# A change to a kernel

A Trainium2 kernel in raw Bass. Each change is traced through the code before it is run; then its result is given, and at the end why.

## The inputs

From the reference program:

~~~python
kernel_name = 'mk_dlrm_tower_d1_rec_r8_a0dd41'
~~~

The reference program's inputs, by name, type and shape:

~~~text
r_dense_t: float32 [2048, 256]
ids: int32 [2048, 26]
tbl_0: float32 [1000, 64]
tbl_1: float32 [1000, 64]
tbl_2: float32 [1250, 64]
tbl_3: float32 [1000, 64]
tbl_4: float32 [1250, 64]
tbl_5: float32 [125000, 64]
tbl_6: float32 [1250, 64]
tbl_7: float32 [1000, 64]
tbl_8: float32 [12500, 64]
tbl_9: float32 [1250, 64]
tbl_10: float32 [1000, 64]
tbl_11: float32 [1250, 64]
tbl_12: float32 [125000, 64]
tbl_13: float32 [1000, 64]
tbl_14: float32 [1000, 64]
tbl_15: float32 [1250, 64]
tbl_16: float32 [12500, 64]
tbl_17: float32 [125000, 64]
tbl_18: float32 [1000, 64]
tbl_19: float32 [12500, 64]
tbl_20: float32 [1250, 64]
tbl_21: float32 [1000, 64]
tbl_22: float32 [1000, 64]
tbl_23: float32 [1250, 64]
tbl_24: float32 [1000, 64]
tbl_25: float32 [1250, 64]
W_top1: float32 [768, 512]
b_top1: float32 [512]
W_top2: float32 [512, 256]
b_top2: float32 [256]
W_top3: float32 [256, 1]
L0_rec_Wd: float32 [128, 256]
L0_rec_gd: float32 [128]
L0_rec_bd: float32 [128]
L0_rec_Ws: float32 [128, 64]
L0_rec_gs: float32 [128]
L0_rec_bs: float32 [128]
L0_rec_Wsi: float32 [32, 26]
L0_rec_gsi: float32 [32]
L0_rec_bsi: float32 [32]
L0_rec_Wl: float32 [512, 528]
L0_rec_gl: float32 [512]
L0_rec_bl: float32 [512]
~~~

## The kernel

This version passes the check below. Parts that the changes do not touch are left out, as marked.

~~~python
from contextlib import ExitStack
import concourse.bass as bass
from concourse import mybir
F32 = mybir.dt.float32
I32 = mybir.dt.int32
F32R = mybir.dt.float32r
ALU = mybir.AluOpType
ACT = mybir.ActivationFunctionType
AX_X = mybir.AxisListType.X
P = 128
BATCH = 2048
N_TABLES = 26
D_SPARSE = 64
D_DENSE = 256
E = 128
PROJ = 32
MAXD = 512
DIMS_IN_USE = 384
TOP1 = 512
TOP2 = 256
EPS = 1e-5
TILES = BATCH // P
QUAD = 4
GROUPS = P // QUAD
CHUNKS = 8
GPC = GROUPS // CHUNKS
SLOTS = GPC * QUAD
ROWS = QUAD * N_TABLES
MIX_K = ROWS + 1
BLOCKS = P * N_TABLES // P // 2
ZCOLS = PROJ + 2
EXTRA = 66
CONST_ROW = 64
ZK = DIMS_IN_USE // P
DK = D_DENSE // P
BATCHES = [(0, 4), (4, 7), (7, 10), (10, 13)]
FIRST_PAIR, LAST_PAIR = 0, TILES // 2 - 1
PAIR_Q = 8
PAIR_CHUNKS = 5
PAIR_PARTS = [(0, 16, 0, 0, 0), (16, 16, 0, 1, 0), (8, 16, 8, 2, 0), (24, 8, 8, 3, 0), (24, 8, 24, 3, 64),
              (16, 16, 16, 4, 0)]
ZQ = PAIR_CHUNKS + 1
PAIR_PARTS.append((0, PROJ, PROJ, PAIR_CHUNKS, 0))
ZS_PARTS = [(0, 3), (3, ZQ)]
ZS_DMAS = [QUAD * sum(lo <= cc < hi for _, _, _, cc, _ in PAIR_PARTS) for lo, hi in ZS_PARTS]
WL_STEPS = {6: (0, 1), 7: (2,), 0: (3, 4, 5)}
def at_least(count):
    return max(count, 0) if isinstance(count, int) else count
def columns():
    at, where = 0, {}
    for name, n in (("gp", PAIR_CHUNKS), ("bp", PAIR_CHUNKS), ("gq", PAIR_CHUNKS), ("bq", PAIR_CHUNKS), ("share", PAIR_CHUNKS), ("gd", 1), ("bd", 1), ("gl", ZK), ("bl", ZK),
                    ("b1", TOP1 // P), ("b2", TOP2 // P), ("w3", TOP2 // P), ("gx", 1), ("bx", 1), ("one", 1)):
        where[name] = (at, at + n)
        at += n
    return where, at
def dlrm_tower(nc, rows, ids, row_offsets, dense, ws, mix, bs_row, gs_rows, wd, wl_pairs, wl_x, pick_p, pick_q, ident,
               cols, w1, w2, y):
    where, n_cols = columns()
    with ExitStack() as ctx:
        def sb(name, shape, dt=F32):
            return ctx.enter_context(nc.sbuf_tensor(name, shape, dt))
        def bank(name):
            return ctx.enter_context(nc.psum_tensor(name, [P, 512], F32))
        def sem(name):
            return ctx.enter_context(nc.semaphore(name))
        col = sb("col_sb", [P, n_cols])
        ident_sb = sb("ident_sb", [P, P])
# ... lines 68 to 78 left out
        wd_sb = sb("wd_sb", [P, DK, E])
# ... lines 80 to 92 left out
        w1_sb = sb("w1_sb", [P, ZK + DK, TOP1])
        w2_sb = sb("w2_sb", [P, TOP1 // P, TOP2])
        ones = sb("ones_sb", [P, 1])
        zero_one = sb("zero_one", [P, 2])
# ... lines 97 to 101 left out
        gate_dve = sb("gate_dve", [1, 1])
# ... lines 103 to 115 left out
        zs = [sb(f"zs{b}", [P, ZQ, P]) for b in range(2)]
        dense_x = [sb(f"dense_x{b}", [P, DK, P]) for b in range(2)]
        x_stats = sb("x_stats", [P, 6])
        x_mv = sb("x_mv", [P, 2])
        x_sd = sb("x_sd", [P, 1])
        x_r = sb("x_r", [P, 1])
        xn = sb("xn_sb", [P, E])
        x_t = [sb(f"x_t{b}", [P, P]) for b in range(2)]
        o_stats = sb("o_stats", [P, 6])
        o_mv = sb("o_mv", [P, 2])
        o_sd = sb("o_sd", [P, 1])
        o_r = sb("o_r", [P, 1])
        zn = sb("zn_sb", [P, DIMS_IN_USE])
        zs_hi = sb("zs_hi", [P, ZQ, P], F32R)
        zs_lo = sb("zs_lo", [P, ZQ, P], F32R)
        top_in = sb("top_in", [P, ZK + DK, P])
        h1 = sb("h1_sb", [P, TOP1 // P, P])
        h2 = sb("h2_sb", [P, TOP2 // P, P])
        y_rows = sb("y_rows", [1, TILES, P])
        p_emb = bank("p_emb")
        p_y0 = [bank(f"p_y0_{b}") for b in range(2)]
        p_y1 = [bank(f"p_y1_{b}") for b in range(2)]
        p_z = bank("p_z")
        p_out = bank("p_out")
        p_mlp = bank("p_mlp")
        def c(name, i=0, p0=0, p1=P):
            return col[p0:p1, where[name][0] + i:where[name][0] + i + 1]
        weights_in = sem("weights_in")
        late_weights_in = sem("late_weights_in")
        top_weights_in = sem("top_weights_in")
# ... lines 146 to 170 left out
        dense_m_in = sem("dense_m_in")
        x_mm = sem("x_mm")
        x_sd_ready = sem("x_sd_ready")
        x_step = sem("x_step")
        xn_ready = sem("xn_ready")
        xt_tp = sem("xt_tp")
        x_ready = sem("x_ready")
        sx_mm = sem("sx_mm")
        sx_ready = sem("sx_ready")
        out_mm = sem("out_mm")
        o_step = sem("o_step")
        o_sd_ready = sem("o_sd_ready")
        zn_ready = sem("zn_ready")
        z_tp = sem("z_tp")
        z_t_ready = sem("z_t_ready")
        top1_mm = sem("top1_mm")
        zs_hi_ready = sem("zs_hi_ready")
        zs_lo_ready = sem("zs_lo_ready")
        h1_ready = sem("h1_ready")
        top2_mm = sem("top2_mm")
        h2_ready = sem("h2_ready")
        top3_mm = sem("top3_mm")
        y_ready = sem("y_ready")
# ... lines 194 to 198 left out
        mix_sum_ready = sem("mix_sum_ready")
# ... lines 200 to 203 left out
        wl_extra_ready = sem("wl_extra_ready")
        wl_hi_ready = sem("wl_hi_ready")
        wl_lo_ready = sem("wl_lo_ready")
        SMALL_LOADS, LATE_LOADS, TOP_LOADS = 9, 4, 2
        block = ctx.enter_context(nc.Block())
        def tile_no(it, b):
            return it * 2 + b
        def exists(t):
            return 0 <= t < TILES if isinstance(t, int) else True
        def is_chunk(s):
            return 0 <= s < TILES * CHUNKS if isinstance(s, int) else True
        def walk(engine, pair):
            pair(FIRST_PAIR)
            with engine.Fori(FIRST_PAIR + 1, LAST_PAIR) as it:
                pair(it)
            pair(LAST_PAIR)
            pair(LAST_PAIR + 1)
        @block.sync
        def _(sp):
            for b in range(2):
                sp.dma_start(ids_raw[:, b, :], ids[b]).then_inc(ids_in[b], 16)
            sp.dma_start(offs[:], row_offsets).then_inc(weights_in, 16)
            sp.dma_start(ws_sb[:], ws).then_inc(weights_in, 16)
            sp.dma_start(ident_sb[:], ident).then_inc(weights_in, 16)
            sp.dma_start(mix_sb[0:ROWS], mix).then_inc(weights_in, 16)
            sp.dma_start(wd_sb[:], wd).then_inc(weights_in, 16)
            sp.dma_start(dense_x[0][:], dense[0]).then_inc(dense_x_in[0], 16)
            sp.dma_start(col[:], cols).then_inc(weights_in, 16)
            sp.dma_start(gs_sb[:], gs_rows).then_inc(weights_in, 16)
            for b in range(2):
                sp.dma_start(y0s[b][ROWS:MIX_K], bs_row).then_inc(weights_in, 16)
            sp.dma_start(pick_p_sb[:], pick_p).then_inc(late_weights_in, 16)
            sp.dma_start(pick_q_sb[:], pick_q).then_inc(late_weights_in, 16)
            sp.dma_start(wlx_raw[:], wl_x).then_inc(late_weights_in, 16)
            sp.dma_start(wl_raw[:], wl_pairs).then_inc(late_weights_in, 16)
            sp.dma_start(w1_sb[:], w1).then_inc(top_weights_in, 16)
            sp.dma_start(w2_sb[:], w2).then_inc(top_weights_in, 16)
            sp.wait_ge(mix_sum_ready, 1)
            sp.dma_start(mix_sb[ROWS:MIX_K], mix_sum[:].rearrange("o (j p) -> o j p", j=QUAD)).then_inc(mix_sum_in, 16)
            def tile(it, b):
                t = tile_no(it, b)
                if exists(t - 2):
                    sp.wait_ge(top1_mm, at_least((t - 2) * 2))
                    sp.dma_start(top_in[:, ZK:ZK + DK, :], dense[t - 2]).then_inc(dense_m_in, 16)
                if exists(t + 1):
                    sp.wait_ge(x_mm, at_least(t))
                    sp.dma_start(dense_x[1 - b][:], dense[t + 1]).then_inc(dense_x_in[1 - b], 16)
                if exists(t + 2):
                    sp.wait_ge(idx_ready, at_least(t + 1))
                    sp.dma_start(ids_raw[:, b, :], ids[t + 2]).then_inc(ids_in[b], 16)
                if exists(t - 1):
                    sp.wait_ge(zt_ready, at_least(t * CHUNKS))
                    for p0, n_p, q0, cc, row in PAIR_PARTS:
                        n_q = PAIR_Q if cc < PAIR_CHUNKS else 2
                        part = 0 if cc < ZS_PARTS[0][1] else 1
                        for j in range(QUAD):
                            sp.dma_start(zs[1 - b][row:row + n_p * n_q, cc, 32 * j:32 * j + 32],
                                         zt[1 - b][32 * j + p0:32 * j + p0 + n_p, q0:q0 + n_q, :]
                                         ).then_inc(zs_in[1 - b][part], 16)
            def pair(it):
                for b in range(2):
                    tile(it, b)
            walk(sp, pair)
            sp.wait_ge(y_ready, TILES)
            sp.dma_start(y, y_rows[:]).then_inc(y_out, 16)
            sp.wait_ge(y_out, 16)
        @block.gpsimd
        def _(pool):
            def tile(it, b):
                t = tile_no(it, b)
                if not exists(t):
                    return
                pool.wait_ge(constants_set, 1)
                pool.wait_ge(idx_ready, at_least(t + 1))
                pool.wait_ge(gate_passed, at_least(t))
                nc.gpsimd.tensor_tensor(gate[:, 1:2], gate[:, 0:1], gate[:, 0:1], ALU.add).then_inc(gate_passed, 1)
                for i in range(BLOCKS):
                    for h in range(2):
                        blk = h * BLOCKS + i
                        nc.gpsimd.indirect_dma_start(
                            emb[b][:, i, h, :], None, rows,
                            bass.IndirectOffsetOnAxis(ap=idx[:, b, blk:blk + 1], axis=0),
                        ).then_inc(rows_in[b][i], 16)
            def pair(it):
                for b in range(2):
                    tile(it, b)
            walk(pool, pair)
        @block.tensor
        def _(pe):
# ... lines 293 to 299 left out
                last.then_inc(emb_tp, 1)
            def x_matmul(t, b):
                pe.wait_ge(dense_x_in[b], at_least((t - b) * 8 + 16))
                pe.wait_ge(y_ready, at_least(t - 2))
                for kc in range(DK):
                    last = nc.tensor.matmul(p_mlp[:, 0:E], dense_x[b][:, kc, :], wd_sb[:, kc, :],
                                            start=kc == 0, stop=kc == DK - 1)
                last.then_inc(x_mm, 1)
            def fold_matmul():
                pe.wait_ge(late_weights_in, 16 * LATE_LOADS)
                pe.wait_ge(fold_ready, 1)
                for cc in range(PAIR_CHUNKS):
                    nc.tensor.matmul(p_out[0:EXTRA, :], fold_z[:, cc, :], wl_raw[:, cc, :], start=cc == 0, stop=False)
                nc.tensor.matmul(p_out[0:EXTRA, :], fold_x[:], wlx_raw[:], start=False, stop=True).then_inc(fold_mm, 1)
            def wl_matmul(t, k):
                if k == 6:
                    pe.wait_ge(zs_lo_ready, at_least(2 * t + 1))
                    pe.wait_ge(zn_ready, at_least(t))
                    pe.wait_ge(wl_lo_ready, 1)
                if k == 0:
                    pe.wait_ge(zs_lo_ready, at_least(2 * t + 2))
                for cc in WL_STEPS[k]:
                    n = P if cc < PAIR_CHUNKS else EXTRA
                    for z, w in ((zs_hi, wl_hi), (zs_hi, wl_lo), (zs_lo, wl_hi)):
                        last = nc.tensor.matmul(p_out[:], z[0:n, cc, :], w[0:n, cc, :],
                                                start=cc == 0 and z is zs_hi and w is wl_hi,
                                                stop=cc == ZQ - 1 and z is zs_lo)
                if k == 0:
                    last.then_inc(out_mm, 1)
            def x_transpose(t):
                pe.wait_ge(xn_ready, at_least(t + 1))
                nc.tensor.transpose(p_mlp[:, 0:P], xn[:], ident_sb[:]).then_inc(xt_tp, 1)
            pe.wait_ge(centred, 2)
            nc.tensor.matmul(p_mlp[0:1, 0:P], ones[0:ROWS, :], mix_sb[0:ROWS].rearrange("r j p -> r (j p)"),
                             start=True, stop=True).then_inc(mix_sum_mm, 1)
            pe.wait_ge(weights_in, 16 * SMALL_LOADS)
            pe.wait_ge(mix_sum_ready, 1)
            x_matmul(0, 0)
            embed_transposes(0, 0, 0)
            pe.wait_ge(mix_sum_in, 16)
            pe.wait_ge(ws_lo_ready, 1)
            def step(it, b, k):
# ... lines 342 to 374 left out
                                                    nbuf[m][:, slot, 0:PROJ], nbuf[m][:, slot, :],
                                                    start=True, stop=True, tile_position=(0, 32 * j))
                    last.then_inc(z_ready, 1)
                if k == 0 and exists(t):
                    x_transpose(t)
                if k == 1 and exists(t):
                    pe.wait_ge(x_ready, at_least(t + 1))
                    nc.tensor.matmul(p_mlp[CONST_ROW:CONST_ROW + 2, 0:P], zero_one[:], x_t[b][:],
                                     start=True, stop=True, tile_position=(0, CONST_ROW)).then_inc(sx_mm, 1)
                if k in (6, 7) and exists(t - 1):
                    wl_matmul(t - 1, k)
                if k == 0 and exists(t - 2):
                    wl_matmul(t - 2, k)
                if k == 2 and exists(t - 2):
                    pe.wait_ge(zn_ready, at_least(t - 1))
                    if exists(t):
                        pe.wait_ge(sx_ready, at_least(t + 1))
                    else:
                        pe.wait_ge(y_ready, at_least(t - 2))
                    for kc in range(ZK):
                        last = nc.tensor.transpose(p_mlp[:, kc * P:(kc + 1) * P], zn[:, kc * P:(kc + 1) * P],
                                                   ident_sb[:])
                    last.then_inc(z_tp, 1)
                if k in (3, 4) and exists(t - 2):
                    if k == 3:
                        pe.wait_ge(z_t_ready, at_least(t - 1))
                        pe.wait_ge(dense_m_in, at_least((t - 1) * 16))
                        pe.wait_ge(top_weights_in, 16 * TOP_LOADS)
                    for mo in range(2 * (k - 3), 2 * (k - 3) + 2):
                        for kc in range(ZK + DK):
                            last = nc.tensor.matmul(p_mlp[:, mo * P:(mo + 1) * P], w1_sb[:, kc, mo * P:(mo + 1) * P],
                                                    top_in[:, kc, :], start=kc == 0, stop=kc == ZK + DK - 1)
                    last.then_inc(top1_mm, 1)
                if k == 5 and exists(t - 2):
                    pe.wait_ge(h1_ready, at_least(t - 1))
                    for mo in range(TOP2 // P):
                        for kc in range(TOP1 // P):
                            last = nc.tensor.matmul(p_mlp[:, mo * P:(mo + 1) * P], w2_sb[:, kc, mo * P:(mo + 1) * P],
                                                    h1[:, kc, :], start=kc == 0, stop=kc == TOP1 // P - 1)
                    last.then_inc(top2_mm, 1)
                if k == 6 and exists(t - 2):
                    pe.wait_ge(h2_ready, at_least(t - 1))
                    for kc in range(TOP2 // P):
                        last = nc.tensor.matmul(p_mlp[0:1, 0:P], c("w3", kc), h2[:, kc, :],
                                                start=kc == 0, stop=kc == TOP2 // P - 1)
                    last.then_inc(top3_mm, 1)
                if k == 7 and exists(t + 1):
                    x_matmul(t + 1, 1 - b)
                if k == 4 and isinstance(t, int) and t == 0:
                    fold_matmul()
            def pair(it):
                for b in range(2):
                    for k in range(CHUNKS):
                        step(it, b, k)
            walk(pe, pair)
        @block.scalar
        def _(act):
            def embed_copy(t, q):
                lo, hi = BATCHES[q]
                act.wait_ge(emb_tp, at_least(t * 4 + q + 1))
                act.wait_ge(y0_ready, at_least((t - 1) * CHUNKS + 2 * q + 3))
                nc.scalar.copy(emb_hi[:, lo * P:hi * P], p_emb[:, 0:(hi - lo) * P]).then_inc(emb_hi_ready, 1)
            def x_root(t):
                act.wait_ge(x_step, at_least(t * 3 + 2))
                nc.scalar.activation(x_sd[:], x_mv[:, 1:2], ACT.Sqrt, bias=eps[:]).then_inc(x_sd_ready, 1)
            def x_copy(t, b):
                act.wait_ge(xt_tp, at_least(t + 1))
                act.wait_ge(n_ready, at_least((t - 1) * CHUNKS))
                act.wait_ge(sx_mm, at_least(t - 1))
                nc.scalar.activation(x_t[b][:], p_mlp[:, 0:P], ACT.Identity, scale=c("gd"),
                                     bias=c("bd")).then_inc(x_ready, 1)
            act.wait_ge(constants_set, 1)
            act.wait_ge(weights_in, 16 * SMALL_LOADS)
            act.wait_ge(centred, 1)
            nc.scalar.copy(ws_hi[:], ws_sb[:]).then_inc(ws_hi_ready, 1)
            x_root(0)
            embed_copy(0, 0)
            def prepare_weights(k):
                if k == 5:
                    act.wait_ge(fold_mm, 1)
                    nc.scalar.copy(wl_extra[:], p_out[0:EXTRA, :]).then_inc(wl_extra_ready, 1)
                    act.wait_ge(wl_scaled, 1)
                    act.wait_ge(wl_extra_ready, 1)
                    for cc in range(PAIR_CHUNKS):
                        nc.scalar.copy(wl_hi[:, cc, :], wl_raw[:, cc, :])
                    nc.scalar.copy(wl_hi[0:EXTRA, PAIR_CHUNKS, :], wl_extra[:]).then_inc(wl_hi_ready, 1)
            def step(it, b, k):
                t = tile_no(it, b)
# ... lines 463 to 481 left out
                if is_chunk(s - 1):
                    m = (k - 1) % 2
                    act.wait_ge(y1_ready, at_least(s))
                    nc.scalar.activation(y1sq[:].rearrange("e s p -> e (s p)"), p_y1[m][:], ACT.Square
                                         ).then_inc(sq_ready, 1)
                if is_chunk(s - 3):
                    kz, bz = (k - 3) % CHUNKS, b if k >= 3 else 1 - b
                    act.wait_ge(z_ready, at_least(s - 2))
                    if kz == 0:
                        for part in range(2):
                            act.wait_ge(zs_in[b][part], at_least(it * (16 * ZS_DMAS[part])))
                    nc.scalar.copy(zt[bz][:, :, GPC * kz:GPC * (kz + 1)].rearrange("p q g -> p g q"),
                                   p_z[:, 0:GPC * ZCOLS].rearrange("p (g q) -> p g q", g=GPC)).then_inc(zt_ready, 1)
                if k == 0 and exists(t):
                    x_copy(t, b)
                if k == 1 and exists(t):
                    act.wait_ge(sx_mm, at_least(t + 1))
                    act.wait_ge(zs_lo_ready, at_least(2 * (t - 1)))
                    nc.scalar.activation(zs[b][CONST_ROW:CONST_ROW + 2, ZQ - 1, :],
                                         p_mlp[CONST_ROW:CONST_ROW + 2, 0:P], ACT.Identity,
                                         bias=c("one", 0, CONST_ROW, CONST_ROW + 2)).then_inc(sx_ready, 1)
                if k == 1 and exists(t - 2):
                    act.wait_ge(o_step, at_least((t - 2) * 3 + 2))
                    nc.scalar.activation(o_sd[:], o_mv[:, 1:2], ACT.Sqrt, bias=eps[:]).then_inc(o_sd_ready, 1)
                if k == 2 and exists(t - 2):
                    act.wait_ge(z_tp, at_least(t - 1))
                    for kc in range(ZK):
                        last = nc.scalar.activation(top_in[:, kc, :], p_mlp[:, kc * P:(kc + 1) * P], ACT.Identity,
                                                    scale=c("gl", kc), bias=c("bl", kc))
                    last.then_inc(z_t_ready, 1)
                if k == 4 and exists(t - 2):
                    act.wait_ge(top1_mm, at_least((t - 1) * 2))
                    for mo in range(TOP1 // P):
                        last = nc.scalar.activation(h1[:, mo, :], p_mlp[:, mo * P:(mo + 1) * P], ACT.Relu,
                                                    bias=c("b1", mo))
                    last.then_inc(h1_ready, 1)
                if k in (5, 7) and exists(t - 1):
                    part = 0 if k == 5 else 1
                    lo, hi = ZS_PARTS[part]
                    act.wait_ge(zs_in[1 - b][part], at_least((it + b) * (16 * ZS_DMAS[part])))
                    if part == 0:
                        act.wait_ge(out_mm, at_least(t - 1))
                    else:
                        act.wait_ge(sx_ready, at_least(t))
                    nc.scalar.copy(zs_hi[:, lo:hi, :], zs[1 - b][:, lo:hi, :]).then_inc(zs_hi_ready, 1)
                if k == 5 and exists(t - 2):
                    act.wait_ge(top2_mm, at_least(t - 1))
                    for mo in range(TOP2 // P):
                        last = nc.scalar.activation(h2[:, mo, :], p_mlp[:, mo * P:(mo + 1) * P], ACT.Relu,
                                                    bias=c("b2", mo))
                    last.then_inc(h2_ready, 1)
                if k == 6 and exists(t - 2):
                    act.wait_ge(top3_mm, at_least(t - 1))
                    nc.scalar.copy(y_rows[:, t - 2, :], p_mlp[0:1, 0:P]).then_inc(y_ready, 1)
                if k == 7 and exists(t + 1):
                    x_root(t + 1)
                if isinstance(t, int) and t == 0:
                    prepare_weights(k)
            def pair(it):
                for b in range(2):
                    for k in range(CHUNKS):
                        step(it, b, k)
            walk(act, pair)
        @block.vector
        def _(dve):
            def x_norm(t):
                dve.wait_ge(x_mm, at_least(t + 1))
                nc.vector.bn_stats(x_stats[:], p_mlp[:, 0:E]).then_inc(x_step, 1)
                dve.wait_ge(x_step, at_least(t * 3 + 1))
                nc.vector.memset(gate_dve[:], 0.0)
                nc.vector.bn_aggr(x_mv[:], x_stats[:]).then_inc(x_step, 1)
                dve.wait_ge(x_sd_ready, at_least(t + 1))
                nc.vector.reciprocal(x_r[:], x_sd[:]).then_inc(x_step, 1)
                dve.wait_ge(x_step, at_least(t * 3 + 3))
                dve.wait_ge(xt_tp, at_least(t))
                nc.vector.tensor_scalar(xn[:], p_mlp[:, 0:E], x_mv[:, 0:1], x_r[:], ALU.subtract, ALU.mult
                                        ).then_inc(xn_ready, 1)
            def embed_rest(t, q):
                lo, hi = BATCHES[q]
                dve.wait_ge(emb_hi_ready, at_least(t * 4 + q + 1))
                nc.vector.tensor_tensor(emb_lo[:, lo * P:hi * P], p_emb[:, 0:(hi - lo) * P],
                                        emb_hi[:, lo * P:hi * P].bitcast(F32), ALU.subtract).then_inc(emb_lo_ready, 1)
            def indices(b):
                nc.vector.tensor_tensor(idx[:, b, :], ids_raw[:, b, :], offs[:], ALU.add).then_inc(idx_ready, 1)
# ... lines 566 to 584 left out
            nc.vector.tensor_scalar(ws_mean[:], ws_mean[:], 1.0 / E, None, ALU.mult).then_inc(mean_step, 1)
            nc.vector.tensor_scalar(mix_mean[:], mix_mean[:], 1.0 / PROJ, None, ALU.mult).then_inc(mean_step, 1)
            dve.wait_ge(mean_step, 4)
            nc.vector.tensor_tensor(ws_sb[:], ws_sb[:], ws_mean[:].unsqueeze(2).to_broadcast([P, 2, E]),
                                    ALU.subtract).then_inc(centred, 1)
            nc.vector.tensor_tensor(mix_sb[0:ROWS], mix_sb[0:ROWS],
                                    mix_mean[:].unsqueeze(2).to_broadcast([ROWS, QUAD, PROJ]),
                                    ALU.subtract).then_inc(centred, 1)
            dve.wait_ge(ws_hi_ready, 1)
            nc.vector.tensor_tensor(ws_lo[:], ws_sb[:], ws_hi[:].bitcast(F32), ALU.subtract).then_inc(ws_lo_ready, 1)
            dve.wait_ge(mix_sum_mm, 1)
            nc.vector.tensor_copy(mix_sum[:], p_mlp[0:1, 0:P]).then_inc(mix_sum_ready, 1)
            x_norm(0)
            embed_rest(0, 0)
            def prepare_weights(k):
                share = col[:, where["share"][0]:where["share"][1]]
                gq = col[:, where["gq"][0]:where["gq"][1]]
                bq = col[:, where["bq"][0]:where["bq"][1]]
                if k == 2:
                    nc.vector.tensor_tensor(gain_p[:], col[:, where["gp"][0]:where["gp"][1]], share, ALU.mult
                                            ).then_inc(fold_step, 1)
                    nc.vector.tensor_tensor(offset_p[:], col[:, where["bp"][0]:where["bp"][1]], share, ALU.mult
                                            ).then_inc(fold_step, 1)
                    dve.wait_ge(fold_step, 2)
                    nc.vector.tensor_tensor(pair_gain[:], gain_p[:], gq, ALU.mult).then_inc(fold_step, 1)
                    nc.vector.tensor_tensor(sum_p[:], gain_p[:], bq, ALU.mult).then_inc(fold_step, 1)
                    nc.vector.tensor_tensor(sum_q[:], offset_p[:], gq, ALU.mult).then_inc(fold_step, 1)
                    nc.vector.tensor_tensor(sum_pq[:], offset_p[:], bq, ALU.mult).then_inc(fold_step, 1)
                    dve.wait_ge(fold_step, 6)
                    dve.wait_ge(late_weights_in, 16 * LATE_LOADS)
                    for cc in range(PAIR_CHUNKS):
                        nc.vector.tensor_scalar(fold_z[:, cc, 1:2 * PROJ:2], pick_p_sb[:, cc, :], sum_p[:, cc:cc + 1],
                                                None, ALU.mult).then_inc(fold_step, 1)
                        nc.vector.tensor_scalar(fold_z[:, cc, CONST_ROW:CONST_ROW + 1], sum_pq[:, cc:cc + 1],
                                                float(E), None, ALU.mult).then_inc(fold_step, 1)
                    dve.wait_ge(fold_step, 6 + 2 * PAIR_CHUNKS)
                    for cc in range(PAIR_CHUNKS):
                        nc.vector.scalar_tensor_tensor(fold_z[:, cc, 1:2 * PROJ:2], pick_q_sb[:, cc, :],
                                                       sum_q[:, cc:cc + 1], fold_z[:, cc, 1:2 * PROJ:2],
                                                       ALU.mult, ALU.add)
                    nc.vector.tensor_scalar(fold_x[:, 0:2 * PROJ:2], ident_sb[0:PROJ, 0:PROJ], c("gx", 0, 0, PROJ),
                                            None, ALU.mult)
                    nc.vector.tensor_copy(fold_x[:, CONST_ROW + 1:EXTRA], c("bx", 0, 0, PROJ)).then_inc(fold_ready, 1)
                if k == 5:
                    dve.wait_ge(fold_mm, 1)
                    for cc in range(PAIR_CHUNKS):
                        last = nc.vector.tensor_scalar(wl_raw[:, cc, :], wl_raw[:, cc, :], pair_gain[:, cc:cc + 1],
                                                       None, ALU.mult)
                    last.then_inc(wl_scaled, 1)
                    dve.wait_ge(wl_scaled, 1)
                    dve.wait_ge(wl_hi_ready, 1)
                    for cc in range(PAIR_CHUNKS):
                        nc.vector.tensor_tensor(wl_lo[:, cc, :], wl_raw[:, cc, :], wl_hi[:, cc, :].bitcast(F32),
                                                ALU.subtract)
                    nc.vector.tensor_tensor(wl_lo[0:EXTRA, PAIR_CHUNKS, :], wl_extra[:],
                                            wl_hi[0:EXTRA, PAIR_CHUNKS, :].bitcast(F32), ALU.subtract
                                            ).then_inc(wl_lo_ready, 1)
            def step(it, b, k):
                t = tile_no(it, b)
                s = t * CHUNKS + k
                if is_chunk(s - 2):
# ... lines 646 to 653 left out
                    dve.wait_ge(sd1_ready, at_least(s - 1))
                    nc.vector.reciprocal(r1[:], sd1[:]).then_inc(r1_ready, 1)
                    dve.wait_ge(r1_ready, at_least(s - 1))
                    nc.vector.tensor_tensor(nbuf[m][:, :, 0:PROJ],
# ... lines 658 to 661 left out
                    embed_rest(t, (k + 1) // 2)
                if k == 7 and exists(t + 1):
                    embed_rest(t + 1, 0)
                if is_chunk(s):
                    m = k % 2
                    dve.wait_ge(sd0_ready, at_least(s + 1))
                    nc.vector.reciprocal(r0[:, m, :], sd0[:, m, :]).then_inc(r0_ready, 1)
                    dve.wait_ge(r0_ready, at_least(s + 1))
                    dve.wait_ge(y1_ready, at_least(s - 1))
# ... lines 671 to 674 left out
                if is_chunk(s - 1):
                    dve.wait_ge(sq_ready, at_least(s))
                    nc.vector.reduce_sum(v1[:], y1sq[:], axis=AX_X).then_inc(v1_ready, 1)
                if k == 7 and exists(t + 1):
                    x_norm(t + 1)
                if k == 6 and exists(t + 2):
                    dve.wait_ge(ids_in[b], at_least((it + 2) * 16))
                    dve.wait_ge(emb_tp, at_least(t * 4 + 4))
                    indices(b)
                if k == 1 and exists(t - 2):
                    dve.wait_ge(out_mm, at_least(t - 1))
                    nc.vector.bn_stats(o_stats[:], p_out[:]).then_inc(o_step, 1)
                    dve.wait_ge(o_step, at_least((t - 2) * 3 + 1))
                    nc.vector.memset(gate_dve[:], 0.0)
                    nc.vector.bn_aggr(o_mv[:], o_stats[:]).then_inc(o_step, 1)
                    dve.wait_ge(o_sd_ready, at_least(t - 1))
                    nc.vector.reciprocal(o_r[:], o_sd[:]).then_inc(o_step, 1)
                    dve.wait_ge(o_step, at_least((t - 1) * 3))
                    nc.vector.tensor_scalar(zn[:], p_out[:, 0:DIMS_IN_USE], o_mv[:, 0:1], o_r[:],
                                            ALU.subtract, ALU.mult).then_inc(zn_ready, 1)
                if k in (5, 7) and exists(t - 1):
                    part = 0 if k == 5 else 1
                    lo, hi = ZS_PARTS[part]
                    dve.wait_ge(zs_hi_ready, at_least(2 * (t - 1) + part + 1))
                    nc.vector.tensor_tensor(zs_lo[:, lo:hi, :], zs[1 - b][:, lo:hi, :],
                                            zs_hi[:, lo:hi, :].bitcast(F32), ALU.subtract).then_inc(zs_lo_ready, 1)
                if isinstance(t, int) and t == 0:
                    prepare_weights(k)
            def pair(it):
                for b in range(2):
                    for k in range(CHUNKS):
                        step(it, b, k)
            walk(dve, pair)
def lay_out(inputs):
# ... lines 709 to 730 left out
    out["bs_row"] = np.tile(w["bs"], GPC).reshape(1, GPC, E)
    out["gs_rows"] = np.tile(w["gs"], (ROWS, 1))
# ... lines 733 to 750 left out
    out["cols"] = np.concatenate([
# ... lines 752 to 754 left out
        np.tile(w["gsi"], QUAD)[:, None], np.tile(w["bsi"], QUAD)[:, None],
        np.eye(P, dtype=np.float32)[:, CONST_ROW:CONST_ROW + 1]], axis=1)
# ... lines 757 to 760 left out
def kernel(**inputs):
# ... lines 762 to 766 left out
    for name, a in lay_out(inputs).items():
        arrays[f"in_{name}"] = a
        args[name] = nc.dram_tensor(f"in_{name}", a.shape, mybir.dt.from_np(a.dtype), kind="ExternalInput").ap()
    y = nc.dram_tensor("out_y", (1, TILES, P), F32, kind="ExternalOutput").ap()
# ... lines 771 to 775 left out
~~~

## The check

Each version is built for the chip and then run in the instruction-level simulator with its race detector on. The run must end, and the outputs must be finite and agree with the reference within bounds. A version can fail by a data race, a semaphore race, a deadlock, NaN or inf, wrong values, a read of memory that it has not written, or a refusal by the build. The simulator fills memory that was never written with NaN and refuses most reads of bytes that still belong to an earlier tile. The race detector takes semaphore waits and drains, with what follows from them, as order. Queue order serves between TensorE's matmuls and transposes, except in the row-tile case below; on another engine it does not order a compute instruction's write after an earlier compute instruction's read, whatever the distance. It also counts as data races, when nothing orders them, two engines on one PSUM bank and 32-partition quadrant, reads included; two matmuls from different row tiles of one tiling mode into one bank and quadrant; and two Pool instructions in which different Q7 cores both read or both write the same 16 partitions, the cores being counted from each operand's start partition. A wait on an engine's compute instruction covers its earlier compute instructions. Most reads of SBUF or PSUM bytes last written under another tensor's name are refused, padding included.

## Change 1, to the kernel above

~~~diff
--- before.py
+++ after.py
@@ -34,7 +34,7 @@
 ZK = DIMS_IN_USE // P
 DK = D_DENSE // P
 BATCHES = [(0, 4), (4, 7), (7, 10), (10, 13)]
-FIRST_PAIR, LAST_PAIR = 0, TILES // 2 - 1
+LAST_PAIR = TILES // 2 - 1
 PAIR_Q = 8
 PAIR_CHUNKS = 5
 PAIR_PARTS = [(0, 16, 0, 0, 0), (16, 16, 0, 1, 0), (8, 16, 8, 2, 0), (24, 8, 8, 3, 0), (24, 8, 24, 3, 64),
@@ -43,7 +43,9 @@
 PAIR_PARTS.append((0, PROJ, PROJ, PAIR_CHUNKS, 0))
 ZS_PARTS = [(0, 3), (3, ZQ)]
 ZS_DMAS = [QUAD * sum(lo <= cc < hi for _, _, _, cc, _ in PAIR_PARTS) for lo, hi in ZS_PARTS]
-WL_STEPS = {6: (0, 1), 7: (2,), 0: (3, 4, 5)}
+WL_STEPS = {0: (0, 1), 1: (2, 3), 2: (4, 5)}
+TOP1_PAIRS = [(mo, kc) for mo in range(TOP1 // P) for kc in range(ZK + DK)]
+TOP1_STEPS = {5: TOP1_PAIRS[:7], 6: TOP1_PAIRS[7:14], 7: TOP1_PAIRS[14:]}
 def at_least(count):
     return max(count, 0) if isinstance(count, int) else count
 def columns():
@@ -137,6 +139,7 @@
         p_y1 = [bank(f"p_y1_{b}") for b in range(2)]
         p_z = bank("p_z")
         p_out = bank("p_out")
+        p_x = p_out[:, 0:P]
         p_mlp = bank("p_mlp")
         def c(name, i=0, p0=0, p1=P):
             return col[p0:p1, where[name][0] + i:where[name][0] + i + 1]
@@ -213,11 +216,13 @@
         def is_chunk(s):
             return 0 <= s < TILES * CHUNKS if isinstance(s, int) else True
         def walk(engine, pair):
-            pair(FIRST_PAIR)
-            with engine.Fori(FIRST_PAIR + 1, LAST_PAIR) as it:
+            pair(0)
+            pair(1)
+            with engine.Fori(2, LAST_PAIR) as it:
                 pair(it)
             pair(LAST_PAIR)
             pair(LAST_PAIR + 1)
+            pair(LAST_PAIR + 2)
         @block.sync
         def _(sp):
             for b in range(2):
@@ -243,7 +248,7 @@
             def tile(it, b):
                 t = tile_no(it, b)
                 if exists(t - 2):
-                    sp.wait_ge(top1_mm, at_least((t - 2) * 2))
+                    sp.wait_ge(top1_mm, at_least(t - 2))
                     sp.dma_start(top_in[:, ZK:ZK + DK, :], dense[t - 2]).then_inc(dense_m_in, 16)
                 if exists(t + 1):
                     sp.wait_ge(x_mm, at_least(t))
@@ -300,23 +305,29 @@
                 last.then_inc(emb_tp, 1)
             def x_matmul(t, b):
                 pe.wait_ge(dense_x_in[b], at_least((t - b) * 8 + 16))
-                pe.wait_ge(y_ready, at_least(t - 2))
+                if not isinstance(t, int) or t >= 3:
+                    pe.wait_ge(zn_ready, t - 2)
+                elif t > 0:
+                    pe.wait_ge(wl_extra_ready, 1)
                 for kc in range(DK):
-                    last = nc.tensor.matmul(p_mlp[:, 0:E], dense_x[b][:, kc, :], wd_sb[:, kc, :],
+                    last = nc.tensor.matmul(p_x, dense_x[b][:, kc, :], wd_sb[:, kc, :],
                                             start=kc == 0, stop=kc == DK - 1)
                 last.then_inc(x_mm, 1)
             def fold_matmul():
                 pe.wait_ge(late_weights_in, 16 * LATE_LOADS)
                 pe.wait_ge(fold_ready, 1)
+                pe.wait_ge(sx_ready, 1)
                 for cc in range(PAIR_CHUNKS):
                     nc.tensor.matmul(p_out[0:EXTRA, :], fold_z[:, cc, :], wl_raw[:, cc, :], start=cc == 0, stop=False)
                 nc.tensor.matmul(p_out[0:EXTRA, :], fold_x[:], wlx_raw[:], start=False, stop=True).then_inc(fold_mm, 1)
             def wl_matmul(t, k):
-                if k == 6:
+                if k == 0:
+                    sums = min(t + 3, TILES) if isinstance(t, int) else t + 3
+                    pe.wait_ge(sx_ready, sums)
                     pe.wait_ge(zs_lo_ready, at_least(2 * t + 1))
                     pe.wait_ge(zn_ready, at_least(t))
                     pe.wait_ge(wl_lo_ready, 1)
-                if k == 0:
+                if k == 1:
                     pe.wait_ge(zs_lo_ready, at_least(2 * t + 2))
                 for cc in WL_STEPS[k]:
                     n = P if cc < PAIR_CHUNKS else EXTRA
@@ -324,17 +335,22 @@
                         last = nc.tensor.matmul(p_out[:], z[0:n, cc, :], w[0:n, cc, :],
                                                 start=cc == 0 and z is zs_hi and w is wl_hi,
                                                 stop=cc == ZQ - 1 and z is zs_lo)
-                if k == 0:
+                if k == 2:
                     last.then_inc(out_mm, 1)
             def x_transpose(t):
-                pe.wait_ge(xn_ready, at_least(t + 1))
-                nc.tensor.transpose(p_mlp[:, 0:P], xn[:], ident_sb[:]).then_inc(xt_tp, 1)
+                pe.wait_ge(xn_ready, t + 1)
+                nc.tensor.transpose(p_x, xn[:], ident_sb[:]).then_inc(xt_tp, 1)
+            def x_sum(t, b):
+                pe.wait_ge(x_ready, t + 1)
+                nc.tensor.matmul(p_out[CONST_ROW:CONST_ROW + 2, 0:P], zero_one[:], x_t[b][:],
+                                 start=True, stop=True, tile_position=(0, CONST_ROW)).then_inc(sx_mm, 1)
             pe.wait_ge(centred, 2)
             nc.tensor.matmul(p_mlp[0:1, 0:P], ones[0:ROWS, :], mix_sb[0:ROWS].rearrange("r j p -> r (j p)"),
                              start=True, stop=True).then_inc(mix_sum_mm, 1)
             pe.wait_ge(weights_in, 16 * SMALL_LOADS)
-            pe.wait_ge(mix_sum_ready, 1)
             x_matmul(0, 0)
+            x_transpose(0)
+            x_sum(0, 0)
             embed_transposes(0, 0, 0)
             pe.wait_ge(mix_sum_in, 16)
             pe.wait_ge(ws_lo_ready, 1)
@@ -375,51 +391,44 @@
                                                     nbuf[m][:, slot, 0:PROJ], nbuf[m][:, slot, :],
                                                     start=True, stop=True, tile_position=(0, 32 * j))
                     last.then_inc(z_ready, 1)
-                if k == 0 and exists(t):
-                    x_transpose(t)
-                if k == 1 and exists(t):
-                    pe.wait_ge(x_ready, at_least(t + 1))
-                    nc.tensor.matmul(p_mlp[CONST_ROW:CONST_ROW + 2, 0:P], zero_one[:], x_t[b][:],
-                                     start=True, stop=True, tile_position=(0, CONST_ROW)).then_inc(sx_mm, 1)
-                if k in (6, 7) and exists(t - 1):
-                    wl_matmul(t - 1, k)
-                if k == 0 and exists(t - 2):
+                if k < 3 and exists(t - 2):
                     wl_matmul(t - 2, k)
-                if k == 2 and exists(t - 2):
-                    pe.wait_ge(zn_ready, at_least(t - 1))
-                    if exists(t):
-                        pe.wait_ge(sx_ready, at_least(t + 1))
-                    else:
-                        pe.wait_ge(y_ready, at_least(t - 2))
-                    for kc in range(ZK):
-                        last = nc.tensor.transpose(p_mlp[:, kc * P:(kc + 1) * P], zn[:, kc * P:(kc + 1) * P],
-                                                   ident_sb[:])
-                    last.then_inc(z_tp, 1)
-                if k in (3, 4) and exists(t - 2):
-                    if k == 3:
-                        pe.wait_ge(z_t_ready, at_least(t - 1))
-                        pe.wait_ge(dense_m_in, at_least((t - 1) * 16))
-                        pe.wait_ge(top_weights_in, 16 * TOP_LOADS)
-                    for mo in range(2 * (k - 3), 2 * (k - 3) + 2):
-                        for kc in range(ZK + DK):
-                            last = nc.tensor.matmul(p_mlp[:, mo * P:(mo + 1) * P], w1_sb[:, kc, mo * P:(mo + 1) * P],
-                                                    top_in[:, kc, :], start=kc == 0, stop=kc == ZK + DK - 1)
-                    last.then_inc(top1_mm, 1)
-                if k == 5 and exists(t - 2):
-                    pe.wait_ge(h1_ready, at_least(t - 1))
+                if k == 3 and exists(t - 3):
+                    pe.wait_ge(h1_ready, at_least(t - 2))
                     for mo in range(TOP2 // P):
                         for kc in range(TOP1 // P):
                             last = nc.tensor.matmul(p_mlp[:, mo * P:(mo + 1) * P], w2_sb[:, kc, mo * P:(mo + 1) * P],
                                                     h1[:, kc, :], start=kc == 0, stop=kc == TOP1 // P - 1)
                     last.then_inc(top2_mm, 1)
-                if k == 6 and exists(t - 2):
-                    pe.wait_ge(h2_ready, at_least(t - 1))
+                if k == 4 and exists(t - 3):
+                    pe.wait_ge(h2_ready, at_least(t - 2))
                     for kc in range(TOP2 // P):
                         last = nc.tensor.matmul(p_mlp[0:1, 0:P], c("w3", kc), h2[:, kc, :],
                                                 start=kc == 0, stop=kc == TOP2 // P - 1)
                     last.then_inc(top3_mm, 1)
+                if k == 4 and exists(t - 2):
+                    pe.wait_ge(zn_ready, at_least(t - 1))
+                    pe.wait_ge(y_ready, at_least(t - 2))
+                    for kc in range(ZK):
+                        last = nc.tensor.transpose(p_mlp[:, kc * P:(kc + 1) * P], zn[:, kc * P:(kc + 1) * P],
+                                                   ident_sb[:])
+                    last.then_inc(z_tp, 1)
+                if k >= 5 and exists(t - 2):
+                    if k == 5:
+                        pe.wait_ge(z_t_ready, at_least(t - 1))
+                        pe.wait_ge(dense_m_in, at_least((t - 1) * 16))
+                        pe.wait_ge(top_weights_in, 16 * TOP_LOADS)
+                    for mo, kc in TOP1_STEPS[k]:
+                        last = nc.tensor.matmul(p_mlp[:, mo * P:(mo + 1) * P], w1_sb[:, kc, mo * P:(mo + 1) * P],
+                                                top_in[:, kc, :], start=kc == 0, stop=kc == ZK + DK - 1)
+                    if k == 7:
+                        last.then_inc(top1_mm, 1)
+                if k == 5 and exists(t + 1):
+                    x_matmul(t + 1, 1 - b)
+                if k == 6 and exists(t + 1):
+                    x_transpose(t + 1)
                 if k == 7 and exists(t + 1):
-                    x_matmul(t + 1, 1 - b)
+                    x_sum(t + 1, 1 - b)
                 if k == 4 and isinstance(t, int) and t == 0:
                     fold_matmul()
             def pair(it):
@@ -441,13 +450,21 @@
                 act.wait_ge(xt_tp, at_least(t + 1))
                 act.wait_ge(n_ready, at_least((t - 1) * CHUNKS))
                 act.wait_ge(sx_mm, at_least(t - 1))
-                nc.scalar.activation(x_t[b][:], p_mlp[:, 0:P], ACT.Identity, scale=c("gd"),
+                nc.scalar.activation(x_t[b][:], p_x, ACT.Identity, scale=c("gd"),
                                      bias=c("bd")).then_inc(x_ready, 1)
+            def x_sum_copy(t, b):
+                act.wait_ge(sx_mm, t + 1)
+                act.wait_ge(zs_lo_ready, at_least(2 * (t - 1)))
+                nc.scalar.activation(zs[b][CONST_ROW:CONST_ROW + 2, ZQ - 1, :],
+                                     p_out[CONST_ROW:CONST_ROW + 2, 0:P], ACT.Identity,
+                                     bias=c("one", 0, CONST_ROW, CONST_ROW + 2)).then_inc(sx_ready, 1)
             act.wait_ge(constants_set, 1)
             act.wait_ge(weights_in, 16 * SMALL_LOADS)
             act.wait_ge(centred, 1)
             nc.scalar.copy(ws_hi[:], ws_sb[:]).then_inc(ws_hi_ready, 1)
             x_root(0)
+            x_copy(0, 0)
+            x_sum_copy(0, 0)
             embed_copy(0, 0)
             def prepare_weights(k):
                 if k == 5:
@@ -492,31 +509,34 @@
                             act.wait_ge(zs_in[b][part], at_least(it * (16 * ZS_DMAS[part])))
                     nc.scalar.copy(zt[bz][:, :, GPC * kz:GPC * (kz + 1)].rearrange("p q g -> p g q"),
                                    p_z[:, 0:GPC * ZCOLS].rearrange("p (g q) -> p g q", g=GPC)).then_inc(zt_ready, 1)
-                if k == 0 and exists(t):
-                    x_copy(t, b)
-                if k == 1 and exists(t):
-                    act.wait_ge(sx_mm, at_least(t + 1))
-                    act.wait_ge(zs_lo_ready, at_least(2 * (t - 1)))
-                    nc.scalar.activation(zs[b][CONST_ROW:CONST_ROW + 2, ZQ - 1, :],
-                                         p_mlp[CONST_ROW:CONST_ROW + 2, 0:P], ACT.Identity,
-                                         bias=c("one", 0, CONST_ROW, CONST_ROW + 2)).then_inc(sx_ready, 1)
-                if k == 1 and exists(t - 2):
+                if k == 0 and exists(t - 3):
+                    act.wait_ge(top1_mm, at_least(t - 2))
+                    for mo in range(TOP1 // P):
+                        last = nc.scalar.activation(h1[:, mo, :], p_mlp[:, mo * P:(mo + 1) * P], ACT.Relu,
+                                                    bias=c("b1", mo))
+                    last.then_inc(h1_ready, 1)
+                if k == 3 and exists(t - 2):
                     act.wait_ge(o_step, at_least((t - 2) * 3 + 2))
                     nc.scalar.activation(o_sd[:], o_mv[:, 1:2], ACT.Sqrt, bias=eps[:]).then_inc(o_sd_ready, 1)
-                if k == 2 and exists(t - 2):
+                if k == 3 and exists(t - 3):
+                    act.wait_ge(top2_mm, at_least(t - 2))
+                    for mo in range(TOP2 // P):
+                        last = nc.scalar.activation(h2[:, mo, :], p_mlp[:, mo * P:(mo + 1) * P], ACT.Relu,
+                                                    bias=c("b2", mo))
+                    last.then_inc(h2_ready, 1)
+                if k == 4 and exists(t - 3):
+                    act.wait_ge(top3_mm, at_least(t - 2))
+                    nc.scalar.copy(y_rows[:, t - 3, :], p_mlp[0:1, 0:P]).then_inc(y_ready, 1)
+                if k == 5 and exists(t + 1):
+                    x_root(t + 1)
+                if k == 4 and exists(t - 2):
                     act.wait_ge(z_tp, at_least(t - 1))
                     for kc in range(ZK):
                         last = nc.scalar.activation(top_in[:, kc, :], p_mlp[:, kc * P:(kc + 1) * P], ACT.Identity,
                                                     scale=c("gl", kc), bias=c("bl", kc))
                     last.then_inc(z_t_ready, 1)
-                if k == 4 and exists(t - 2):
-                    act.wait_ge(top1_mm, at_least((t - 1) * 2))
-                    for mo in range(TOP1 // P):
-                        last = nc.scalar.activation(h1[:, mo, :], p_mlp[:, mo * P:(mo + 1) * P], ACT.Relu,
-                                                    bias=c("b1", mo))
-                    last.then_inc(h1_ready, 1)
-                if k in (5, 7) and exists(t - 1):
-                    part = 0 if k == 5 else 1
+                if k in (6, 7) and exists(t - 1):
+                    part = k - 6
                     lo, hi = ZS_PARTS[part]
                     act.wait_ge(zs_in[1 - b][part], at_least((it + b) * (16 * ZS_DMAS[part])))
                     if part == 0:
@@ -524,17 +544,10 @@
                     else:
                         act.wait_ge(sx_ready, at_least(t))
                     nc.scalar.copy(zs_hi[:, lo:hi, :], zs[1 - b][:, lo:hi, :]).then_inc(zs_hi_ready, 1)
-                if k == 5 and exists(t - 2):
-                    act.wait_ge(top2_mm, at_least(t - 1))
-                    for mo in range(TOP2 // P):
-                        last = nc.scalar.activation(h2[:, mo, :], p_mlp[:, mo * P:(mo + 1) * P], ACT.Relu,
-                                                    bias=c("b2", mo))
-                    last.then_inc(h2_ready, 1)
-                if k == 6 and exists(t - 2):
-                    act.wait_ge(top3_mm, at_least(t - 1))
-                    nc.scalar.copy(y_rows[:, t - 2, :], p_mlp[0:1, 0:P]).then_inc(y_ready, 1)
+                if k == 6 and exists(t + 1):
+                    x_copy(t + 1, 1 - b)
                 if k == 7 and exists(t + 1):
-                    x_root(t + 1)
+                    x_sum_copy(t + 1, 1 - b)
                 if isinstance(t, int) and t == 0:
                     prepare_weights(k)
             def pair(it):
@@ -544,18 +557,31 @@
             walk(act, pair)
         @block.vector
         def _(dve):
-            def x_norm(t):
+            def x_statistics(t):
                 dve.wait_ge(x_mm, at_least(t + 1))
-                nc.vector.bn_stats(x_stats[:], p_mlp[:, 0:E]).then_inc(x_step, 1)
+                nc.vector.bn_stats(x_stats[:], p_x).then_inc(x_step, 1)
                 dve.wait_ge(x_step, at_least(t * 3 + 1))
                 nc.vector.memset(gate_dve[:], 0.0)
                 nc.vector.bn_aggr(x_mv[:], x_stats[:]).then_inc(x_step, 1)
+            def x_norm(t):
                 dve.wait_ge(x_sd_ready, at_least(t + 1))
                 nc.vector.reciprocal(x_r[:], x_sd[:]).then_inc(x_step, 1)
                 dve.wait_ge(x_step, at_least(t * 3 + 3))
                 dve.wait_ge(xt_tp, at_least(t))
-                nc.vector.tensor_scalar(xn[:], p_mlp[:, 0:E], x_mv[:, 0:1], x_r[:], ALU.subtract, ALU.mult
+                nc.vector.tensor_scalar(xn[:], p_x, x_mv[:, 0:1], x_r[:], ALU.subtract, ALU.mult
                                         ).then_inc(xn_ready, 1)
+            def out_statistics(t):
+                dve.wait_ge(out_mm, at_least(t + 1))
+                nc.vector.bn_stats(o_stats[:], p_out[:]).then_inc(o_step, 1)
+                dve.wait_ge(o_step, at_least(t * 3 + 1))
+                nc.vector.memset(gate_dve[:], 0.0)
+                nc.vector.bn_aggr(o_mv[:], o_stats[:]).then_inc(o_step, 1)
+            def out_norm(t):
+                dve.wait_ge(o_sd_ready, at_least(t + 1))
+                nc.vector.reciprocal(o_r[:], o_sd[:]).then_inc(o_step, 1)
+                dve.wait_ge(o_step, at_least(t * 3 + 3))
+                nc.vector.tensor_scalar(zn[:], p_out[:, 0:DIMS_IN_USE], o_mv[:, 0:1], o_r[:],
+                                        ALU.subtract, ALU.mult).then_inc(zn_ready, 1)
             def embed_rest(t, q):
                 lo, hi = BATCHES[q]
                 dve.wait_ge(emb_hi_ready, at_least(t * 4 + q + 1))
@@ -594,6 +620,7 @@
             nc.vector.tensor_tensor(ws_lo[:], ws_sb[:], ws_hi[:].bitcast(F32), ALU.subtract).then_inc(ws_lo_ready, 1)
             dve.wait_ge(mix_sum_mm, 1)
             nc.vector.tensor_copy(mix_sum[:], p_mlp[0:1, 0:P]).then_inc(mix_sum_ready, 1)
+            x_statistics(0)
             x_norm(0)
             embed_rest(0, 0)
             def prepare_weights(k):
@@ -662,6 +689,10 @@
                     embed_rest(t, (k + 1) // 2)
                 if k == 7 and exists(t + 1):
                     embed_rest(t + 1, 0)
+                if k == 4 and exists(t - 2):
+                    out_norm(t - 2)
+                if k == 6 and exists(t + 1):
+                    x_norm(t + 1)
                 if is_chunk(s):
                     m = k % 2
                     dve.wait_ge(sd0_ready, at_least(s + 1))
@@ -675,25 +706,16 @@
                 if is_chunk(s - 1):
                     dve.wait_ge(sq_ready, at_least(s))
                     nc.vector.reduce_sum(v1[:], y1sq[:], axis=AX_X).then_inc(v1_ready, 1)
-                if k == 7 and exists(t + 1):
-                    x_norm(t + 1)
+                if k == 5 and exists(t + 1):
+                    x_statistics(t + 1)
                 if k == 6 and exists(t + 2):
                     dve.wait_ge(ids_in[b], at_least((it + 2) * 16))
                     dve.wait_ge(emb_tp, at_least(t * 4 + 4))
                     indices(b)
-                if k == 1 and exists(t - 2):
-                    dve.wait_ge(out_mm, at_least(t - 1))
-                    nc.vector.bn_stats(o_stats[:], p_out[:]).then_inc(o_step, 1)
-                    dve.wait_ge(o_step, at_least((t - 2) * 3 + 1))
-                    nc.vector.memset(gate_dve[:], 0.0)
-                    nc.vector.bn_aggr(o_mv[:], o_stats[:]).then_inc(o_step, 1)
-                    dve.wait_ge(o_sd_ready, at_least(t - 1))
-                    nc.vector.reciprocal(o_r[:], o_sd[:]).then_inc(o_step, 1)
-                    dve.wait_ge(o_step, at_least((t - 1) * 3))
-                    nc.vector.tensor_scalar(zn[:], p_out[:, 0:DIMS_IN_USE], o_mv[:, 0:1], o_r[:],
-                                            ALU.subtract, ALU.mult).then_inc(zn_ready, 1)
-                if k in (5, 7) and exists(t - 1):
-                    part = 0 if k == 5 else 1
+                if k == 3 and exists(t - 2):
+                    out_statistics(t - 2)
+                if k in (6, 7) and exists(t - 1):
+                    part = k - 6
                     lo, hi = ZS_PARTS[part]
                     dve.wait_ge(zs_hi_ready, at_least(2 * (t - 1) + part + 1))
                     nc.vector.tensor_tensor(zs_lo[:, lo:hi, :], zs[1 - b][:, lo:hi, :],
~~~

### Trace

1. Hunks in order.
- Constants: `FIRST_PAIR` goes; `WL_STEPS` becomes `{0: (0, 1), 1: (2, 3), 2: (4, 5)}`; `TOP1_PAIRS` (4×5 = 20 entries) is cut 7/7/6 in `TOP1_STEPS`.
- `p_x = p_out[:, 0:P]`: the x path moves from bank `p_mlp` to bank `p_out`.
- `walk`: pairs 0 and 1 unrolled, loop 2..6, then pairs 7, 8, 9.
- SP: `top1_mm` now counts once per tile.
- PE `x_matmul`: waits on `zn_ready` or `wl_extra_ready`. `fold_matmul` waits on `sx_ready`. `wl_matmul` runs at k 0, 1, 2. `x_transpose` and `x_sum` use `p_out`.
- PE prologue: drops the wait on `mix_sum_ready`, adds `x_transpose(0)` and `x_sum(0, 0)`.
- PE steps: top2 and top3 of t-3 at k 3 and 4, transposes of t-2 at k 4, top1 at k 5 to 7, x work of t+1 at k 5, 6, 7.
- ACT: `x_sum_copy` added; prologue gains `x_copy(0, 0)` and `x_sum_copy(0, 0)`; h1 at k 0, `o_sd` and h2 at k 3, y at k 4, `x_root(t + 1)` at k 5, `top_in` at k 4, `zs_hi` at k 6 and 7.
- DVE: `x_norm` split into `x_statistics` and `x_norm`; the output norm is split likewise; `zs_lo` at k 6 and 7.

2. `walk`: does the last tile drain? With t = 2·it + b, work on t-3 for tile 15 falls at t = 18, which is pair 9, b = 0, and `LAST_PAIR + 2` is 9. In pair 9, t-2 is 16 or 17, so `exists` skips it. The loop covers it = 2..6, t = 4..13, so every tile it names symbolically (t-3 = 1 up to t+2 = 15) exists. Closed by `pair(LAST_PAIR + 2)`.

3. Prologue: can the three engines meet?
- PE issues the mix sum, then `x_matmul(0, 0)`. For t = 0 neither branch waits, so only `dense_x_in[0] >= 16` stands.
- DVE `x_statistics(0)` waits for `x_mm >= 1` and raises `x_step` to 2.
- ACT `x_root(0)` waits for `x_step >= 2`, and raises `x_sd_ready`.
- DVE `x_norm(0)` raises `x_step` to 3 and `xn_ready` to 1.
- PE `x_transpose(0)` then `xt_tp` = 1; ACT `x_copy(0, 0)` clamps its other two waits to 0; PE `x_sum`; ACT `x_sum_copy` makes `sx_ready` 1.
- `embed_copy(0, 0)` follows on ACT, `embed_transposes` on PE, `embed_rest(0, 0)` on DVE, in matching order.

No cycle among the printed waits here.

4. The dropped `mix_sum_ready` wait: DVE reads `p_mlp[0:1, 0:P]` for `mix_sum`. The next PE write to `p_mlp` is the transposes at k 4, t = 2. Before it PE passes `xn_ready >= 1`, whose increment is on a later DVE compute instruction than the copy, and a wait on an engine's compute instruction covers its earlier compute instructions. Closed by `pe.wait_ge(xn_ready, t + 1)`.

5. Steady sharing of `p_out`, middle trip t = 6:
- `wl_matmul(4, 0)` waits for `sx_ready >= 7`, so the x sums of tiles 0..6 are read.
- `out_statistics(4)` at k 3 and `out_norm(4)` at k 4 make `zn_ready` 5.
- `x_matmul(7)` waits `zn_ready >= 5`.
- `x_statistics(7)` and `x_norm(7)` precede `x_transpose(7)` through `xn_ready >= 8`.
- `x_copy(7)` precedes `x_sum` through `x_ready >= 8`, and `x_sum_copy(7)` makes `sx_ready` 8, which `wl_matmul(5, 0)` at t = 7 asks for.

Each pair of engines on the bank is ordered. At t = 17, `sums = min(18, 16)` = 16, reachable.

6. Steady sharing of `p_mlp`: top1 of t-3 ends at k 7 of t-1; ACT reads it at k 0 under `top1_mm >= t-2`; top2 waits `h1_ready >= t-2`; top3 waits `h2_ready >= t-2`; the transposes wait `y_ready >= t-2`; top1 waits `z_t_ready >= t-1`. SP overwrites the dense half of `top_in` after `top1_mm >= t-2`, that is after tile t-3. Ordered.

7. First trips of `x_matmul`. For t = 1 and 2 there is no `zn_ready` yet, so the branch is `pe.wait_ge(wl_extra_ready, 1)`. This protects `p_out[0:EXTRA]`, written by `fold_matmul`, until ACT has copied it. Who increments it, and what must that engine pass first?

The printed increment is in ACT's `prepare_weights`, at k = 5:
`nc.scalar.copy(wl_extra[:], p_out[0:EXTRA, :]).then_inc(wl_extra_ready, 1)`.
It is called at the very end of `step`: `if isinstance(t, int) and t == 0: prepare_weights(k)`.

8. ACT at t = 0, k = 5. Before that last line, `step` now contains `if k == 5 and exists(t + 1): x_root(t + 1)`. `exists(1)` is true, so `x_root(1)` comes first, with `act.wait_ge(x_step, at_least(t * 3 + 2))`, that is `x_step >= 5`.

Count `x_step`: `x_statistics(0)` gives 2 and `x_norm(0)` gives 3. Reaching 5 needs both increments of `x_statistics(1)`.

9. Who supplies these? DVE at t = 0, k = 5 runs `x_statistics(1)`, whose first line is `dve.wait_ge(x_mm, at_least(t + 1))`, so `x_mm >= 2`. `x_mm` is 1 after `x_matmul(0, 0)`. The second increment ends `x_matmul(1, 1)`, which PE issues at t = 0, k = 5.

In that call t = 1: `t >= 3` is false, `t > 0` is true, so PE stops at `wl_extra_ready >= 1`. No matmul of this call is issued before the wait.

10. The chain closes on itself:
- ACT holds the `wl_extra` copy behind `x_step >= 5`.
- DVE holds `x_step` behind `x_mm >= 2`.
- PE holds `x_mm` behind `wl_extra_ready >= 1`.
- `wl_extra_ready` needs the ACT copy.

Is there another way out? ACT waits in its instruction stream, and the Trainium skill gives ScalarE a strict FIFO, so the copy cannot overtake. `fold_matmul` at k 4 can finish (`sx_ready` is 1, and `fold_ready` comes from DVE at k 2), yet raises only `fold_mm`.

The semaphore's other use in the printed code is the wait within `prepare_weights`. Parts of ACT's `step` and of `embed_transposes` are left out, but the `wl_extra` write itself is printed. In the earlier code `x_root(t + 1)` stood at k 7, after this copy, and `x_matmul` at k 7 did not wait on it.

11. Does something fail earlier? Up to t = 0, k = 5 the changed work is the prologue and the fold. `fold_matmul` writes `p_out` after `sx_ready >= 1`, so after the last reader of the x sum, and PE's own writes are in order. The new operands (`p_x` as a PSUM output of TensorE and an input of VectorE and ScalarE, one PSUM tensor per instruction) fit their engines. `p_out` rows 64:66 keep the column tile 64.

12. Weighing: steps 2 to 6 leave no race. Steps 7 to 10 give a cycle of three engines, independent of timing, on the first tile. The forecast is a deadlock: ACT in `x_root(1)`, DVE in `x_statistics(1)` and PE in `x_matmul(1, 1)` wait for ever.

Verdict before the run: it deadlocks (chance of passing: 3 in 100).

### Result

The version deadlocked.

~~~text
DeadlockException: Deadlock detected!
simulate(): machine quiescent with 23 timeline(s) still parked — deadlock:
  core 0 I-1254: parked on SemWait { wait: SyncWait { sync_type: semaphore, id: 191, ant_name: Some("wl_extra_ready"), wait_mode: sem_ge_imm, wait_value: Some(1), wait_reg: None }, receive_overhead_ns: 29 }
  core 0 I-4147: parked on SemWait { wait: SyncWait { sync_type: semaphore, id: 161, ant_name: Some("x_step"), wait_mode: sem_ge_imm, wait_value: Some(5), wait_reg: None }, receive_overhead_ns: 8 }
  core 0 I-5557: parked on SemWait { wait: SyncWait { sync_type: semaphore, id: 159, ant_name: Some("x_mm"), wait_mode: sem_ge_imm, wait_value: Some(2), wait_reg: None }, receive_overhead_ns: 7 }
[cut]
~~~

## Trying a fix

Steps 7 to 10 found this fault. The message matches them: PE is parked on `wl_extra_ready` >= 1, ACT on `x_step` >= 5 and DVE on `x_mm` >= 2; the rest is cut. The repair must put the ACT copy of `wl_extra` before `x_root(1)`, keeping the PE wait that protects `p_out`.

~~~diff
--- before.py
+++ after.py
@@ -528,4 +528,6 @@
                     act.wait_ge(top3_mm, at_least(t - 2))
                     nc.scalar.copy(y_rows[:, t - 3, :], p_mlp[0:1, 0:P]).then_inc(y_ready, 1)
+                if isinstance(t, int) and t == 0:
+                    prepare_weights(k)
                 if k == 5 and exists(t + 1):
                     x_root(t + 1)
@@ -549,6 +551,4 @@
                 if k == 7 and exists(t + 1):
                     x_sum_copy(t + 1, 1 - b)
-                if isinstance(t, int) and t == 0:
-                    prepare_weights(k)
             def pair(it):
                 for b in range(2):
~~~

ACT copies `wl_extra` after `fold_mm`; PE then issues `x_matmul(1, 1)`, DVE passes `x_statistics(1)` and raises `wl_scaled`, ACT raises `wl_hi_ready` and only then waits in `x_root(1)`. DVE waits for `wl_hi_ready` meanwhile, which needs nothing later from DVE. No count changes. The risk left is a fault hidden behind this one: `x_matmul(2, 0)` has no direct wait on `x_sum_copy(1)` and likely relies on waits in left-out PE lines. A pass is expected. Chance of passing: 86 in 100.

The patched version passed the check.

The run confirms that the cycle is gone and that no race shows in the simulator; the patched version was not run on a chip. The patch cures the fault and keeps the PE wait. In the first tile `x_root(1)` now stands behind the weight copies on ACT. The forecast's remark on `x_matmul(2, 0)` guessed at left-out PE lines; the pass does not show which wait orders it.

## Why change 1 failed

The rule comes from the code: each engine runs its waits in program order, so a copy that another engine waits for may not stand behind a wait which that engine feeds, directly or through a third engine, only after its own wait for the copy. Before the change the copy at k = 5 preceded `x_root(t + 1)` at k = 7, and the first three `x_matmul` calls waited only on `dense_x_in` and on `y_ready` with a count of 0 or less.

A chip would hang too: the debugging page of the Trainium skill names an unsatisfiable set of semaphore waits as a cause of hangs.

The trace in hindsight. The forecast was right, by the right cause. Steps 7 to 10 decided it, and their counts hold.

The remark in step 10 that parts of `step` and `embed_transposes` are left out is fair, and the message settles that doubt: the three parked waits are the ones named.

The orderings closed in steps 4 to 6 between tiles were not reached by the failing run, which stopped in the first tile. The patched version's pass supports them in the simulator only, since its two edits move one call on ACT and leave those lines alone.

To carry over. When a change gives an engine a new wait, or moves a wait in front of an increment that others need, find the step and the place within it where each increment is issued, and check what the issuing engine must pass first, in the unrolled first tiles too.
